# A change to a kernel

A Trainium2 kernel in raw Bass. Each change is traced through the code before it is run; then its result is given, and at the end why.

## The inputs

From the reference program:

~~~python
kernel_name = 'mk_xattn_seq_d2_seqx_r4_999e5a'
~~~

The reference program's inputs, by name, type and shape:

~~~text
x: float32 [1, 2048, 256]
ctx_768: float32 [1, 1601, 192]
L0_xattn_W_proj: float32 [192, 256]
L0_xattn_b_proj: float32 [256]
L0_xattn_g_state: float32 [256]
L0_xattn_beta_state: float32 [256]
L0_xattn_g_input: float32 [256]
L0_xattn_beta_input: float32 [256]
L0_xattn_g_out: float32 [256]
L0_xattn_beta_out: float32 [256]
L0_xattn_W_u: float32 [512, 256]
L0_xattn_b_u: float32 [256]
L0_xattn_W_r: float32 [512, 256]
L0_xattn_b_r: float32 [256]
L0_xattn_W_n: float32 [512, 256]
L0_xattn_b_n: float32 [256]
L1_xattn_ln1_g: float32 [256]
L1_xattn_ln1_b: float32 [256]
L1_xattn_ln2_g: float32 [256]
L1_xattn_ln2_b: float32 [256]
L1_xattn_ln3_g: float32 [256]
L1_xattn_ln3_b: float32 [256]
L1_xattn_sa_wq: float32 [256, 256]
L1_xattn_sa_bq: float32 [256]
L1_xattn_sa_wk: float32 [256, 256]
L1_xattn_sa_bk: float32 [256]
L1_xattn_sa_wv: float32 [256, 256]
L1_xattn_sa_bv: float32 [256]
L1_xattn_sa_wo: float32 [256, 256]
L1_xattn_sa_bo: float32 [256]
L1_xattn_ca_wq: float32 [256, 256]
L1_xattn_ca_bq: float32 [256]
L1_xattn_ca_wk: float32 [256, 192]
L1_xattn_ca_bk: float32 [256]
L1_xattn_ca_wv: float32 [256, 192]
L1_xattn_ca_bv: float32 [256]
L1_xattn_ca_wo: float32 [256, 256]
L1_xattn_ca_bo: float32 [256]
L1_xattn_mlp_w1: float32 [1024, 256]
L1_xattn_mlp_b1: float32 [1024]
L1_xattn_mlp_w2: float32 [256, 1024]
L1_xattn_mlp_b2: float32 [256]
~~~

## The kernel

This version passes the check below. Parts that the changes do not touch are left out, as marked.

~~~python
from contextlib import ExitStack
import numpy as np
import concourse.bass as bass
from concourse import mybir
F32 = mybir.dt.float32
F32R = mybir.dt.float32r
I32 = mybir.dt.int32
ALU = mybir.AluOpType
ACT = mybir.ActivationFunctionType
AX = mybir.AxisListType.X
P = 128
T = 2048
L = 1601
D = 256
CTX = 192
KC = CTX // 2
TILES = T // P
CHUNK = 512
CHUNKS = T // CHUNK
TPC = CHUNK // P
LT = -(-L // P)
LLAST = L - (LT - 1) * P
HEADS, HD = 16, 16
GROUPS = 4
GH = HEADS // GROUPS
GP = GROUPS // 2
HID = 4 * D
# ... lines 28 to 30 left out
NPART = 2
ROWS = 3 * HD
SROW = ROWS
NROW = ROWS + NPART
HALF = 64
LPAD = L + 3
QBLOCK = (0, 0, 1)
KBLOCK = (0, 1, 0)
HP = HEADS // 2
QLOADS = 2 * len(QBLOCK)
QSLOADS = QLOADS + 2
KLOADS = 2 * len(KBLOCK)
BOUND = 32.0 / SCALE
AMGM = 64.0
# ... lines 45 to 51 left out
ROWS1 = ["L1_xattn_sa_bv", "L1_xattn_sa_bo", "L1_xattn_ca_bo", "L1_xattn_mlp_b2"]
# ... lines 53 to 70 left out
class Map:
    def __init__(self, nc, start, end):
        self.nc, self.at, self.end = nc, start, end
    def region(self, nbytes):
        off = self.at
        self.at += -(-nbytes // 32) * 32
        assert self.at <= self.end, (self.at, self.end)
        return off
    def put(self, name, shape, dt, off):
        return self.nc.alloc_sbuf_tensor_at(name, shape, dt, offset=off)
    def new(self, name, shape, dt):
        return self.put(name, shape, dt, self.region(int(np.prod(shape[1:])) * 4))
class Chain:
    def __init__(self, eng, sem):
        self.eng, self.sem, self.base, self.n = eng, sem, 0, 0
# ... lines 86 to 98 left out
def build(nc, ctx, d, out):
    def sem(name):
        return ctx.enter_context(nc.semaphore(name))
# ... lines 102 to 107 left out
    X = m.new("X", [P, TILES, D], F32)
    small = m.new("small", [P, 256], F32)
    flag = m.new("flag", [1, 3], I32)
    oKST = m.region(HP * T * 4)
    oV = m.region(TILES * HEADS * 32 * 4)
    oQST = m.region(HP * CHUNK * 4)
    oP = m.region(4 * 2 * CHUNK * 4)
    oON = m.region(GROUPS * CHUNK * 4 + 2 * CHUNK * 4)
    oREC = m.region(CHUNK * 4)
    oWOP = m.region(GROUPS * D * 4)
    oXH = m.region(TPC * D * 4 + 2 * CHUNK * 4)
    Rp = m.new("Rp", [HEADS, NPART, CHUNK], F32)
    oW1 = m.region(2 * HID * 4)
    oSCR = m.region(8 * CHUNK * 4)
    stack = m.put("stack", [P, HP * T], F32, oKST)
    KST = [stack[:, 0:HP * n].rearrange("p (h n) -> p h n", h=HP) for n in (T, LPAD)]
# ... lines 124 to 129 left out
    REC = m.put("REC", [P, CHUNK], F32, oREC)
# ... lines 131 to 134 left out
    W2 = m.put("W2", [P, HID // P, D], F32, oKST + -(-HP * LPAD * 4 // 32) * 32)
    HIDT = m.put("HIDT", [P, HID // P, CHUNK], F32, oSCR)
    s = Map(nc, oSCR, m.at)
    SQ = s.new("SQ", [P, 2, CHUNK], F32)
# ... lines 139 to 167 stand in the diff
    E1 = m.put("E1", [P, D], F32, oWOP + D * 4)
    E2 = m.put("E2", [P, D], F32, oWOP + 2 * D * 4)
    PS = ctx.enter_context(nc.psum_tensor("PS", [P, 8, CHUNK], F32))
    flat = PS[:, :, :].rearrange("p b n -> p (b n)")
    qd = [nc.dram_tensor(f"q_parts_{a}", [NPART, D, T], F32, kind="Internal").ap() for a in range(2)]
    kd = [nc.dram_tensor(f"k_parts_{a}", [NPART, D, (T, L)[a]], F32, kind="Internal").ap() for a in range(2)]
    sd = [nc.dram_tensor(f"shift_{a}", [NPART, HEADS, T], F32, kind="Internal").ap() for a in range(2)]
    od = nc.dram_tensor("ones_rows", [NPART, HP * T], F32, kind="Internal").ap()
    vd = nc.dram_tensor("v_cross", [P, LT * HEADS * 32], F32, kind="Internal").ap()
    def col(name, c=0):
        i = 2 * COLS.index(name) + c
        return cols[:, i:i + 1]
    def row(name):
        if name in ROWS0:
            return rows0[:, ROWS0.index(name), :]
        return rows1[:, ROWS1.index(name), :]
    BRH, NEGM, NEGR, SUM0, RS0, STAT, AG, NVAR, NA, NB, NY, NI = 0, 2, 4, 6, 8, 10, 40, 50, 54, 58, 62, 66
    KM, KMT, NCF, QM, QMT, TB, FM, MX = 70, 80, 82, 84, 92, 94, 97, 128
    AGX, NYX = 192, 224
# ... lines 187 to 193 stand in the diff
        l0_scores l0_negmax l0_exp l0_pT l0_pT_taken l0_routed l0_hat l0_hatT l0_concat
        l0_gates l0_rtanh l0_ubiased l0_utanh l0_rps l0_candps l0_candz l0_cand l0_x1
        ln1_hat ln1_T ln1_taken qkv_unit v_unit_taken out_stored end_stored""".split()
    S = {n: sem(n) for n in names}
    s_ctx = [sem(f"ctx_loaded{i}") for i in range(len(pieces(L)))]
    s_xt = [sem(f"xt_loaded{i}") for i in range(2)]
    per = """scores exp pv heads paired decided sums sums_taken normed y y_taken hat hT hc unit unit_taken gelu mlp
        mlp_taken out_ready flag_row flag wop""".split()
    A = [{n: sem(f"{('self', 'cross')[a]}_{n}") for n in per} for a in range(2)]
# ... lines 203 to 209 stand in the diff
    KEYS = (T, L)
    def key_rows(a, kt):
        return min(P, KEYS[a] - kt * P)
    CK, SQK, CQ = 0, 2 * CHUNKS, 6 * CHUNKS
    def numbered(entries):
        out, u = [], 0
        for e in entries:
            out.append((None if e[0] in ("norm", "T", "shift") else u,) + e)
            u += e[0] not in ("norm", "T", "shift")
        return out
    pcs = pieces(L)
    stage1 = ([("tokF", n, w, mm) for n, w in pcs for mm in range(2)] + [("tokT", kt, 0, 0) for kt in range(LT)])
    for i, (n, w) in enumerate(pcs):
        stage1 += [("k", n, w, mm) for mm in range(2)]
# ... lines 224 to 239 stand in the diff
        if kind in ("k", "q"):
# ... lines 241 to 252 stand in the diff
    def wait_parts_stored(eng, n, kind=""):
        for mm in range(2):
            eng.wait_ge(S[f"{kind}parts_stored{mm}"], 16 * n)
    def events(a, first):
        NK = NKS[a]
# ... lines 258 to 281 left out
    def _(sp):
        sp.dma_start(WPJ[:], d["Wproj"].rearrange("(c p) n -> p c n", p=KC)).then_inc(S["wproj_loaded"], 16)
# ... lines 284 to 288 left out
        for i in range(len(ROWS0)):
            sp.dma_start(rows0[:, i, :], d["rows0"][i, :].partition_broadcast(P)).then_inc(S["const_loaded"], 16)
            if i == 0:
                for j, n in enumerate(("cak", "cav")):
                    sp.dma_start(CAKV[:, j], d[n].rearrange("(c p) n -> p c n", p=KC)).then_inc(S["cakv_loaded"], 16)
        sp.dma_start(headsum[:], d["headsum"]).then_inc(S["const_loaded"], 16)
        sp.dma_start(od, d["ones"]).then_inc(S["ones_copied"], 16)
        sp.dma_start(ident[:], d["ident"]).then_inc(S["const_loaded"], 16)
        sp.dma_start(spread[:], d["spread"]).then_inc(S["const_loaded"], 16)
        for i in range(2):
            sp.dma_start(XT[:, i], d["xT"].rearrange("(c p) t -> p c t", p=P)[:, :, i * P:(i + 1) * P]) \
                .then_inc(s_xt[i], 16)
        sp.dma_start(X[:], d["x"].rearrange("(n p) d -> p n d", p=P)).then_inc(S["x_loaded"], 16)
        for i, n in enumerate(("Wu", "Wr", "Wn")):
            sp.dma_start(W0[:, i], d[n].rearrange("(c p) n -> p c n", p=P)).then_inc(S["w0_loaded"], 16)
        for i in range(len(ROWS1)):
            sp.dma_start(rows1[:, i, :], d["rows1"][i, :].partition_broadcast(P)).then_inc(S["rows1_loaded"], 16)
# ... lines 306 to 316 stand in the diff
                for b, part in enumerate(QBLOCK):
                    rows = qd[a][part, g * GH * HD:(g + 1) * GH * HD, bass.ds(c * CHUNK, CHUNK)] \
                        .rearrange("(j two d) n -> two d j n", two=2, d=HD)
                    for odd in range(2):
                        at_ = odd * HALF + b * HD
                        sp.dma_start(QST[at_:at_ + HD, 2 * g:2 * g + 2, :], rows[odd]).then_inc(s_to, 16)
            def load_shift(c, g, s_to):
                rows = sd[a][:, g * GH:(g + 1) * GH, bass.ds(c * CHUNK, CHUNK)] \
                    .rearrange("r (j two) n -> two r j n", two=2)
                for odd in range(2):
                    sp.dma_start(QST[odd * HALF + SROW:odd * HALF + NROW, 2 * g:2 * g + 2, :], rows[odd]) \
# ... lines 328 to 353 stand in the diff
                sp.wait_ge(S["v_cross_stored"], 16)
                for g in range(GROUPS):
                    last = (CHUNKS - 1) * GROUPS * NKS[0] + (g + 1) * NKS[0]
# ... lines 357 to 359 left out
                    for b, part in enumerate(KBLOCK):
                        rows = kd[1][part, g * GH * HD:(g + 1) * GH * HD, :] \
                            .rearrange("(j two d) n -> two d j n", two=2, d=HD)
                        for odd in range(2):
                            at_ = odd * HALF + b * HD
                            sp.dma_start(KST[1][at_:at_ + HD, 2 * g:2 * g + 2, 0:L], rows[odd]) \
                                .then_inc(s_kst[1][g], 16)
                    load_q(0, g, s_qst[1][g])
                    load_shift(0, g, s_qst[1][g])
                    if g % 2:
                        sp.wait_ge(A[0]["pv"], last)
                        sp.dma_start(V[:, 0:LT, (g - 1) * GH:(g + 1) * GH, :],
                                     vd.rearrange("p (k h e) -> p k h e", k=LT, h=HEADS)
                                     [:, :, (g - 1) * GH:(g + 1) * GH, :]).then_inc(s_vst[g // 2], 16)
            def general(f):
                _, c0, n = DECIDES[f]
                sp.wait_ge(A[a]["flag"], decision(f)[2])
                bounded = sp.value_load(flag[0:1, f:f + 1], min_val=0, max_val=1)
                def one(c):
                    for g in range(GROUPS):
                        if g:
                            sp.wait_ge(G[f]["max"], (c * GROUPS + g) * GH * TPC)
                        load_q(c0 + c, g, G[f]["q"])
                    sp.wait_ge(G[f]["split"], c + 1)
# ... lines 384 to 406 left out
            else:
                sp.dma_start(W2[:], d["w2T"].rearrange("(c p) n -> p c n", p=P)).then_inc(S["w2_loaded"], 16)
# ... lines 409 to 412 left out
            sp.wait_ge(S["shift_stored"], 16 * CHUNKS * (a + 1))
# ... lines 414 to 423 left out
    def _(gp):
        gp.memset(V[:], 1.0).then_inc(S["v_cleared"], 1)
        def store_parts(u, dst, n, w, mm, place=None):
            buffer, stored, _ = part_buffer(u if place is None else place)
            gp.wait_ge(S["parts_ready"], u + 1)
            gp.sem_inc(S["pool_stepped"], 1)
            gp.dma_start(dst[:, mm * P:(mm + 1) * P, bass.ds(n, w)].rearrange("r p n -> p r n"),
                         buffer[:, :, 0:w]).then_inc(stored, 16)
        def store_shift(i, a, n):
            gp.wait_ge(S["shift_ready"], i + 1)
            gp.sem_inc(S["pool_stepped"], 1)
            gp.dma_start(sd[a][:, :, bass.ds(n, CHUNK)].rearrange("r h n -> h r n"), Rp[:]) \
                .then_inc(S["shift_stored"], 16)
        for i, (n, w) in enumerate(pieces(L)):
            for mm in range(2):
                store_parts(CK + 2 * i + mm, kd[1], n, w, mm)
# ... lines 440 to 446 stand in the diff
            store_shift(i, 0, i * CHUNK)
        with gp.Fori(0, CHUNKS) as c:
            for mm in range(2):
                store_parts(CQ + 2 * c + mm, qd[1], c * CHUNK, CHUNK, mm, CQ + mm)
            store_shift(CHUNKS + c, 1, c * CHUNK)
        with gp.Fori(0, CHUNKS - 1) as c:
            for tt in range(TPC):
                gp.wait_ge(A[1]["out_ready"], c * TPC + tt + 1)
                gp.sem_inc(S["pool_stepped"], 1)
                gp.dma_start(out[bass.ds((c * TPC + tt) * P, P), :], XH[:, tt, :]) \
                    .then_inc(S["out_stored"], 16)
        gp.wait_ge(S["out_stored"], 16 * (TILES - TPC))
    @block.scalar
    def _(act):
        act.wait_ge(S["cols_loaded"], 16)
        for c in range(2):
            act.mul(sm(BRH + c), col("L0_xattn_b_r", c), 0.5).then_inc(S["half_bias"], 1)
        act.wait_ge(S["half_bias"], 2)
        def split(u, bank, w, mm, bias):
            wait(act, S["parts_ready"], u - 1)
            buffer, stored, before = part_buffer(u)
            wait(act, stored, 16 * before)
            wait(act, S["norms"], u // 2)
            act.activation(buffer[:, 1, 0:w], PS[:, bank, 0:w], ACT.Identity, bias=bias)
            act.activation(buffer[:, 0, 0:w].bitcast(F32R), PS[:, bank, 0:w], ACT.Identity, bias=bias)
            act.activation(SQ[:, mm, 0:w], PS[:, bank, 0:w], ACT.Square, bias=bias).then_inc(S["squares"], 1)
        split_unit = CK
        for u, kind, n, w, mm in stage1:
            if kind == "tokF":
                act.wait_ge(S["ctx_unit"], u + 1)
                act.activation(tokF[:, mm, n:n + w], PS[:, u % 4, 0:w], ACT.Identity,
                               bias=col("L0_xattn_b_proj", mm)).then_inc(S["ctx_taken_act"], 1)
# ... lines 479 to 482 left out
        def h_taken(i):
            act.wait_ge(S["ln1_T"], i + 1)
            for c in range(2):
# ... lines 486 to 491 stand in the diff
                wait(act, S["l0_pT"], 4 * i)
                act.activation(PR[:], flat[:, 0:L], ACT.Exp, bias=sm(NEGM + par), scale=SCALE0,
                               accum_out=sm(SUM0 + par)).then_inc(S["l0_exp"], 1)
            if gates:
                act.wait_ge(S["l0_gates"], i - 1)
                wait(act, S["l0_rps"], i - 2)
                for c in range(2):
                    ins = act.activation(TR[:, c, :], PS[:, 7, c * P:(c + 1) * P], ACT.Tanh,
                                         bias=sm(BRH + c), scale=0.5)
                ins.then_inc(S["l0_rtanh"], 1)
            if exp:
                for k in range(4):
                    act.wait_ge(S["l0_pT"], 4 * i + k + 1)
                    if k < 3:
                        act.copy(PT[:, 4 * k:4 * k + 4, :].rearrange("p k q -> p (k q)"), PS[:, 4 + k % 2, :]) \
# ... lines 507 to 512 stand in the diff
                                             + 2 * [("L0_xattn_g_input", "L0_xattn_beta_input")]):
                    ins = act.activation(CF[:, 1 - par, k, :], PS[:, 4, k * P:(k + 1) * P], ACT.Identity,
                                         scale=col(g_, k % 2), bias=col(b_, k % 2))
                ins.then_inc(S["l0_concat"], 1)
            if gates:
                act.wait_ge(S["l0_ubiased"], i - 1)
                act.activation(TU[:], UZ[:], ACT.Tanh, scale=0.5).then_inc(S["l0_utanh"], 1)
                act.wait_ge(S["l0_candz"], i - 1)
# ... lines 521 to 541 stand in the diff
            def gelu(q):
                act.wait_ge(at["unit_taken"], HID // P * (q + 1))
                act.activation(HIDT[:], HIDT[:], ACT.Gelu).then_inc(at["gelu"], 1)
            def chunk(c, first):
                for t in range(steps):
                    kr = key_rows(a, t % NK)
                    for half in range(2):
                        h = (c * steps + t) * 2 + half
                        act.wait_ge(at["scores"], h + 1)
                        if half == 0:
                            wait(act, at["pv"], c * steps + t - 1)
                            if a == 1 and first and t < 2:
                                act.wait_ge(A[0]["pv"], CHUNKS * GROUPS * NKS[0] - 1 + t)
# ... lines 555 to 583 left out
    def _(pe):
        def norm(i, w, bank, halves=range(2)):
            pe.wait_ge(S["squares"], 2 * (i + 1))
            for mm in halves:
                ins = pe.matmul(PS[0:HEADS, bank, 0:w], headsum[:, mm, :], SQ[:, mm, 0:w],
                                start=(mm == 0), stop=(mm == 1))
            if 1 in halves:
                ins.then_inc(S["norms"], 1)
        pe.wait_ge(S["wproj_loaded"], 16)
        for u, kind, n, w, mm in stage1:
            if kind == "norm":
                if n == 0:
                    pe.wait_ge(S["const_loaded"], 16 * (3 + len(ROWS0)))
                wait(pe, S["norms_taken"], n)
                norm(n, w, 6)
                continue
            if u >= 4:
                pe.wait_ge(*taken(stage1, u - 4, 0))
# ... lines 602 to 605 left out
            bank = u % 4
# ... lines 607 to 619 left out
        pe.wait_ge(S["squares"], SQK)
        pe.wait_ge(S["norms_taken"], CHUNKS)
        pe.wait_ge(S["w0_loaded"], 48)
        def h_transposed(i, par):
            pe.wait_ge(S["ln1_hat"], i + 1)
# ... lines 625 to 632 stand in the diff
                    for c in range(2):
                        ins = pe.matmul(PS[:, b, 0:w], XT[:, par, c, :], tokF[:, c, n:n + w],
                                        start=(c == 0), stop=(c == 1))
                ins.then_inc(S["l0_scores"], 1)
            if routed:
                pe.wait_ge(S["l0_pT_taken"], 4 * i)
                wait(pe, S["l0_candz"], i - 2)
# ... lines 640 to 655 left out
            if scores:
                pe.wait_ge(S["l0_exp"], i + 1)
                for k in range(4):
                    if k >= 2:
                        pe.wait_ge(S["l0_pT_taken"], 4 * i + k - 1)
                    for kt in range(4 * k, min(4 * k + 4, LT)):
                        kr = key_rows(1, kt)
# ... lines 663 to 668 stand in the diff
                    pe.wait_ge(S["l0_pT_taken"], 4 * i + 3)
                for k in range(4):
# ... lines 671 to 676 stand in the diff
                    ins = pe.matmul(PS[:, 6, 0:D], RPS[:, c, :] if c < 2 else CF[:, par, c, :],
                                    W0[:, 2, c, :], start=(c == 0), stop=(c == 3))
                ins.then_inc(S["l0_candps"], 1)
            if norm1:
                if scores:
                    pe.wait_ge(S["l0_pT_taken"], 4 * i + 4)
                elif i == TILES:
                    pe.wait_ge(S["l0_pT_taken"], 4 * TILES)
# ... lines 685 to 726 stand in the diff
            def decide(f):
                row_ready = decision(f)[0]
                pe.wait_ge(A[DECIDES[f][0]]["flag_row"], row_ready)
# ... lines 730 to 736 stand in the diff
                bounded = pe.value_load(flag[0:1, f:f + 1], min_val=0, max_val=1)
                def one(c):
                    for g in range(GROUPS):
                        pe.wait_ge(G[f]["q"], 16 * QLOADS * (c * GROUPS + g + 1))
                        for j in range(GH):
                            for tt in range(TPC):
                                if g or j or tt:
                                    pe.wait_ge(G[f]["max"], (c * GROUPS + g) * GH * TPC + j * TPC + tt)
# ... lines 745 to 752 left out
                    pe.wait_ge(G[f]["max"], (c + 1) * GROUPS * GH * TPC)
                    for tt in range(TPC):
                        ins = pe.matmul(PS[0:HEADS, 4, tt * P:(tt + 1) * P], sm(MX + tt * HEADS, HEADS),
                                        ident[:], start=True, stop=True)
                    ins.then_inc(G[f]["rows"], 1)
# ... lines 758 to 765 stand in the diff
                    else:
                        with pe.Fori(0, n_chunks) as c:
                            one(c)
                    pe.wait_ge(G[f]["split"], n_chunks)
                    if f < 2:
                        pe.wait_ge(G[f]["q"], 16 * GROUPS * (QLOADS * n_chunks + QSLOADS))
                if f == 1:
                    pe.sem_inc(at["decided"], 1)
            decide(a)
            general(a)
            def scores(c, n, first):
                h = c * steps * 2 + n
                t, half = n // 2, n % 2
                g, kt = t // NK, t % NK
                kr = key_rows(a, kt)
# ... lines 781 to 786 stand in the diff
                    pe.wait_ge(s_qst[a][g], 16 * QSLOADS * (c + 1))
                wait(pe, at["exp"], h - 1 if n < 2 else h - 2)
                if a == 1 and first and n < 2:
                    pe.wait_ge(A[0]["exp"], 2 * CHUNKS * GROUPS * NKS[0] - 1 + n)
# ... lines 791 to 797 left out
            def pv(c, t):
                g, kt = t // NK, t % NK
# ... lines 800 to 803 left out
                if kt == 0:
                    wait(pe, at["heads"], c * GROUPS + g)
                    if a == 1 and c == 0 and g == 0:
                        pe.wait_ge(A[0]["heads"], CHUNKS * GROUPS)
# ... lines 808 to 946 left out
    def _(ve):
        ch = Chain(ve, S["dve_chain"])
# ... lines 949 to 961 left out
        def stats(src, i, link):
            ve.sem_inc(S["dve_stepped"], 1)
            link(ve.bn_stats(sm(STAT + 6 * i, 6), src))
            ve.sem_inc(S["dve_stepped"], 1)
            link(ve.bn_aggr(sm(AG + 2 * i, 2), sm(STAT + 6 * i, 6)))
        def two(dst, src, link):
            link(ve.tensor_copy(dst[0].bitcast(F32R), src))
            return ve.tensor_tensor(dst[1].bitcast(F32R), src, dst[0], ALU.subtract)
        def parts(i, w, mm):
            u = 2 * i + mm
            hi, lo = (PARTS[:, mm, r, 0:w] for r in range(NPART))
            ve.tensor_tensor(SQ[:, mm, 0:w], lo, lo, ALU.mult).then_inc(S["squares"], 1)
            ve.wait_ge(S["squares"], u + 1)
# ... lines 975 to 977 left out
        def lower_parts(u, w, mm):
            ve.wait_ge(S["squares"], u + 1)
# ... lines 980 to 988 stand in the diff
                ch(ve.tensor_reduce(sm(KMT + a, 1, HEADS), sm(KM + 4 * a, 4, HEADS), AX, ALU.max))
                ch(ve.tensor_scalar(sm(NCF + a, 1, HEADS), sm(KMT + a, 1, HEADS), -1.0 / (2 * AMGM), None,
                                    ALU.mult))
        def shift_rows(j):
            wait(ve, S["shift_stored"], 16 * j)
            two([Rp[:, r, :] for r in range(NPART)], R[:], ch).then_inc(S["shift_ready"], 1)
            ve.wait_ge(S["shift_ready"], j + 1)
        def q_norm(i, n, bank):
            ve.wait_ge(S["norms"], i + 1)
            ch(ve.tensor_scalar(R[:], PS[0:HEADS, bank, :], sm(NCF + 1, 1, HEADS), -AMGM / 2,
                                ALU.mult, ALU.add))
            ve.tensor_reduce(small[0:HEADS, bass.ds(QM + n, 1)], PS[0:HEADS, bank, :], AX, ALU.max) \
                .then_inc(S["norms_taken"], 1)
            ve.wait_ge(S["norms_taken"], i + 1)
            shift_rows(CHUNKS + n)
        def v_features(n, kr):
            return V[0:kr, n, :, :].rearrange("p (b r) (q e) -> p b (r q) e", r=2, e=HD)[:, :, 0:4:3, :]
        ve.wait_ge(S["const_loaded"], 16 * (3 + len(ROWS0)))
        split_unit, took = CK, 0
        for u, kind, n, w, mm in stage1:
# ... lines 1009 to 1013 left out
            if kind in ("tokT", "v"):
                ve.wait_ge(S["ctx_unit"], u + 1)
                kr = key_rows(1, n)
                if kind == "tokT":
                    ve.tensor_tensor(tokT[0:kr, n, :], PS[0:kr, u % 4, 0:D], row("L0_xattn_b_proj")[0:kr],
                                     ALU.add).then_inc(S["ctx_taken_dve"], 1)
                else:
                    if n == 0:
                        ve.wait_ge(S["v_cleared"], 1)
                    ve.tensor_tensor(v_features(n, kr), PS[0:kr, u % 4, 0:D].rearrange("p (b r e) -> p b r e", r=2, e=HD),
                                     row("L1_xattn_ca_bv")[0:kr].rearrange("p (b r e) -> p b r e", r=2, e=HD),
                                     ALU.add).then_inc(S["ctx_taken_dve"], 1)
                took += 1
        ve.wait_ge(S["ctx_taken_dve"], took)
        def x_stats():
            ve.wait_ge(S["x_loaded"], 16)
            for i in range(TILES):
                ins = ve.bn_stats(sm(96 + 6 * i, 6), X[:, i, :])
            ch(ins)
            for i in range(TILES):
# ... lines 1034 to 1039 stand in the diff
                ch(ve.tensor_reduce(sm(NEGR + par), flat[:, 0:L], AX, ALU.max, negate=True))
                ve.tensor_scalar(sm(NEGM + par), sm(NEGR + par), SCALE0, None, ALU.mult) \
                    .then_inc(S["l0_negmax"], 1)
# ... lines 1043 to 1053 left out
            if routed:
                ve.tensor_scalar(XHS[:, 1 - par, 1, :], E1[:], sm(AG + 2), sm(NY + 1), ALU.subtract, ALU.mult)
                ve.tensor_scalar(XHS[:, 1 - par, 0, :], X[:, bass.ds(i - 1, 1), :].rearrange("p o d -> p (o d)"),
                                 small[:, bass.ds(AGX + 2 * (i - 1), 1)], small[:, bass.ds(NYX + i - 1, 1)],
                                 ALU.subtract, ALU.mult).then_inc(S["l0_hat"], 1)
                ve.wait_ge(S["l0_hat"], i)
            if norm1:
                if not routed:
                    ve.wait_ge(S["ln1_T"], i - 5)
# ... lines 1063 to 1068 stand in the diff
                    .then_inc(S["l0_ubiased"], 1)
                ve.wait_ge(S["l0_ubiased"], i - 1)
                ch(ve.tensor_scalar(RPS[:], TR[:], 0.5, 0.5, ALU.mult, ALU.add))
                ve.tensor_tensor(RPS[:], RPS[:], CF[:, par, 0:2, :], ALU.mult).then_inc(S["l0_rps"], 1)
                ve.wait_ge(S["l0_rps"], i - 1)
            if finish:
# ... lines 1075 to 1077 left out
                ve.tensor_tensor(xt, E2[:], row("L0_xattn_beta_out"), ALU.add).then_inc(S["l0_x1"], 1)
                ve.wait_ge(S["l0_x1"], i - 2)
                stats(xt, 2, ch)
            if gates:
                ve.wait_ge(S["l0_candps"], i - 1)
                ve.tensor_tensor(CZ[:], PS[:, 6, 0:D], row("L0_xattn_b_n"), ALU.add) \
                    .then_inc(S["l0_candz"], 1)
                ve.wait_ge(S["l0_candz"], i - 1)
                ve.wait_ge(S["l0_cand"], i - 1)
                xt = X[:, bass.ds(i - 2, 1), :].rearrange("p o d -> p (o d)")
                ch(ve.tensor_tensor(E2[:], CD[:], xt, ALU.subtract))
                ch(ve.scalar_tensor_tensor(out=E2[:], in0=TU[:], scalar=1.0, in1=E2[:],
                                           op0=ALU.add, op1=ALU.mult))
# ... lines 1091 to 1135 stand in the diff
                _, c0, n = DECIDES[f]
                _, column_ready, made = decision(f)
                ve.wait_ge(S["norms_taken"], (3 + a) * CHUNKS if f != 1 else 4 * CHUNKS - 1)
# ... lines 1139 to 1146 left out
            def general(f):
                bounded = ve.value_load(flag[0:1, f:f + 1], min_val=0, max_val=1)
                gch = Chain(ve, G[f]["chain"])
                def one(c):
# ... lines 1151 to 1159 left out
                    ve.wait_ge(G[f]["rows"], c + 1)
                    two([Rp[:, r, :] for r in range(NPART)], PS[0:HEADS, 4, :], gch).then_inc(G[f]["split"], 1)
                    ve.wait_ge(G[f]["split"], c + 1)
# ... lines 1163 to 1197 left out
            def divide(c, g, half, a=a, at=at):
                u = c * GP + g // 2
                part = REC[:, half * D:(half + 1) * D]
# ... lines 1201 to 1309 left out
            before = ch.n
# ... lines 1311 to 1322 left out
def kernel(**inputs):
# ... lines 1324 to 1346 left out
        for half in range(2):
            headsum[p, half, 8 * half + p // HD] = 1.0
        spread[p ^ HD, p] = 1.0
    ones = _np.ones((NPART, HP * T), _np.float32)
# ... lines 1351 to 1361 left out
~~~

## The check

Each version is built for the chip and then run in the instruction-level simulator with its race detector on. The run must end, and the outputs must be finite and agree with the reference within bounds. A version can fail by a data race, a semaphore race, a deadlock, NaN or inf, wrong values, a read of memory that it has not written, or a refusal by the build. The simulator fills memory that was never written with NaN and refuses most reads of bytes that still belong to an earlier tile.

## Change 1, to the kernel above

~~~diff
--- before.py
+++ after.py
@@ -139,29 +139,30 @@
     PARTS = s.new("PARTS", [P, 2, NPART, CHUNK], F32)
     R = s.new("R", [HEADS, CHUNK], F32)
     CAWQ = s.new("CAWQ", [P, 2, D], F32)
-    NQ = m.put("NQ", [HEADS, CHUNKS, CHUNK], F32, oON)
-    KPARTS = m.put("KPARTS", [P, 2, NPART, CHUNK], F32, oON + CHUNKS * CHUNK * 4)
-    assert CHUNKS * CHUNK * 4 + 2 * NPART * CHUNK * 4 <= oXH - oON
+    NQ = [m.put(f"NQ{n}", [HEADS, CHUNK], F32, oQST + (5 + n) * CHUNK * 4 if n < CHUNKS - 1 else oON)
+          for n in range(CHUNKS)]
+    KPARTS = m.put("KPARTS", [P, 2, NPART, CHUNK], F32, oW1)
     hF = m.put("hF", [P, 2, T], F32, oP)
     SAW = m.put("SAW", [P, 3, 2, D], F32, oXH)
     s = Map(nc, oKST, oV)
     ctxT = s.new("ctxT", [KC, 2, L], F32)
+    WPJ = s.new("WPJ", [KC, 2, D], F32)
+    CAKV = s.new("CAKV", [KC, 2, 2, D], F32)
+    assert s.at >= oKST + 2 * T * 4
     tokF = s.new("tokF", [P, 2, L], F32)
     tokT = s.new("tokT", [P, LT, D], F32)
-    WPJ = s.new("WPJ", [KC, 2, D], F32)
-    CAKV = s.new("CAKV", [KC, 2, 2, D], F32)
     PR = s.new("PR", [P, L], F32)
     PT = s.new("PT", [P, LT, P], F32)
     rows0 = s.new("rows0", [P, len(ROWS0), D], F32)
-    s = Map(nc, oQST, oP)
+    s = Map(nc, oQST, oQST + 5 * CHUNK * 4)
     CF = s.new("CF", [P, 2, 4, P], F32)
     XT = s.new("XT", [P, 2, 2, P], F32)
-    XHS = s.new("XHS", [P, 2, 2, D], F32)
     RPS = s.new("RPS", [P, 2, P], F32)
     TR = s.new("TR", [P, 2, P], F32)
     TU = s.new("TU", [P, D], F32)
     W0 = m.put("W0", [P, 3, 4, D], F32, oON)
-    XH1 = m.put("XH1", [P, 2, D], F32, oW1)
+    XH1 = m.put("XH1", [P, 2, D], F32, oXH + 6 * D * 4)
+    XHS = m.put("XHS", [P, 2, 2, D], F32, oXH + 8 * D * 4)
     UZ = m.put("UZ", [P, D], F32, oREC)
     CZ = m.put("CZ", [P, D], F32, oREC + D * 4)
     CD = m.put("CD", [P, D], F32, oWOP)
@@ -187,7 +188,7 @@
     def sm(o, n=1, p=P):
         return small[0:p, o:o + n]
     names = """const_loaded x_loaded w0_loaded wproj_loaded cakv_loaded cols_loaded rows1_loaded
-        saw_loaded w1_loaded w2_loaded v_cleared ones_copied ones_loaded half_bias dve_chain dve_stepped
+        saw_loaded w1_loaded w2_loaded v_cleared ones_copied half_bias dve_chain dve_stepped
         pool_stepped ctx_unit ctx_taken_act ctx_taken_dve parts_ready parts_stored0 parts_stored1
         k_parts_stored0 k_parts_stored1 squares norms norms_taken shift_ready shift_stored
         v_cross_stored
@@ -203,7 +204,8 @@
     maxima = "q scores max rows split stored chain".split()
     G = [{n: sem(f"{f}_exact_{n}") for n in maxima} for f in ("self", "cross", "last")]
     DECIDES = ((0, 0, CHUNKS), (1, 0, CHUNKS - 1), (1, CHUNKS - 1, 1))
-    s_kst = [[sem(f"k_stack{a}_{g}") for g in range(GROUPS)] for a in range(2)]
+    s_kst = [[sem(f"k_stack0_0_{n}") for n in range(CHUNKS)] + [sem(f"k_stack0_{g}") for g in range(1, GROUPS)],
+             [sem(f"k_stack1_{g}") for g in range(GROUPS)]]
     s_vst = [sem(f"v_cross_loaded{g}") for g in range(GP)]
     s_qst = [[sem(f"q_stack{a}_{g}") for g in range(GROUPS)] for a in range(2)]
     NKS = (TILES, LT)
@@ -224,16 +226,22 @@
         stage1 += [("v", kt, 0, 0) for kt in range(LT * i // len(pcs), LT * (i + 1) // len(pcs))]
         stage1 += [("norm", i, w, 0)]
     stage1 = numbered(stage1)
-    stage3 = []
+    stage3, taken3, done3 = [], [], []
     for n in range(CHUNKS):
-        stage3 += [("q", n * CHUNK, CHUNK, mm) for mm in range(2)]
-        if n == 0:
-            stage3 += [("T", i, 0, 0) for i in range(TILES - 2, TILES)]
-        stage3 += [("k", n * CHUNK, CHUNK, 0), ("norm", CHUNKS + 2 * n, CHUNK, 0), ("k", n * CHUNK, CHUNK, 1)]
         vs = [("v", kt, 0, 0) for kt in range(n * TPC, (n + 1) * TPC)]
-        k_norm_ = [("norm", CHUNKS + 2 * n + 1, CHUNK, 0)]
-        stage3 += vs + k_norm_ if n + 1 < CHUNKS else k_norm_ + [("shift", 0, 0, 0)] + vs
-    stage3 = numbered(stage3)
+        ks, qs = ([(kind, n * CHUNK, CHUNK, mm) for mm in range(2)] for kind in "kq")
+        norms = [("norm", CHUNKS + 2 * n + i, CHUNK, 0) for i in range(2)]
+        stage3.append([(10 * n + i,) + e for i, e in
+                       enumerate(ks + vs[:2] + qs[:1] + norms[:1] + qs[1:] + vs[2:] + norms[1:])])
+    counts = {"squares": 6 * CHUNKS - 4 * CHUNKS, "v_unit_taken": 0, "norms_taken": CHUNKS}
+    for e in sum(stage3, []):
+        name = {"v": "v_unit_taken", "norm": "norms_taken"}.get(e[1], "squares")
+        counts[name] += 1
+        taken3.append((S[name], counts[name]))
+        done3.append((done3[-1] if done3 else 0) + (e[1] != "norm"))
+    MIDDLE = 6
+    DENSE = {2 * TPC - 1: 0, 3 * TPC - 1: 1, 5 * TPC - 1: 3}
+    WITHIN = {TILES: stage3[2][:MIDDLE], TILES + 1: stage3[2][MIDDLE:]}
     def taken(plan, u, before):
         kinds = [e[1] for e in plan if e[0] is not None]
         kind = kinds[u]
@@ -241,12 +249,10 @@
             return S["squares"], before + sum(k in ("k", "q") for k in kinds[:u + 1])
         if kind == "tokF":
             return S["ctx_taken_act"], kinds[:u + 1].count("tokF")
-        if before:
-            return S["v_unit_taken"], kinds[:u + 1].count("v")
         return S["ctx_taken_dve"], sum(k in ("tokT", "v") for k in kinds[:u + 1])
     def part_buffer(u):
         i, mm = u // 2, u % 2
-        if CHUNKS <= i < 3 * CHUNKS and (i - CHUNKS) % 2:
+        if CHUNKS <= i < 3 * CHUNKS and (i - CHUNKS) % 2 == 0:
             return KPARTS[:, mm], S[f"k_parts_stored{mm}"], (i - CHUNKS) // 2
         n = i if i < CHUNKS else CHUNKS + (i - CHUNKS) // 2 if i < 3 * CHUNKS else i - CHUNKS
         return PARTS[:, mm], S[f"parts_stored{mm}"], n
@@ -306,11 +312,31 @@
         for i, n in enumerate(("saq", "sak", "sav")):
             sp.dma_start(SAW[:, i], d[n].rearrange("(c p) n -> p c n", p=P)).then_inc(S["saw_loaded"], 16)
         sp.dma_start(CAWQ[:], d["caq"].rearrange("(c p) n -> p c n", p=P)).then_inc(S["saw_loaded"], 16)
-        with sp.Fori(1, TILES // 2) as k:
-            for par in range(2):
-                sp.wait_ge(S["l0_scores"], 2 * k - 1 + par)
-                sp.dma_start(XT[:, par], d["xT"].rearrange("(c p) t -> p c t", p=P)
-                             [:, :, bass.ds((2 * k + par) * P, P)]).then_inc(s_xt[par], 16)
+        def load_ones(pairs, s_to):
+            for odd in range(2):
+                sp.dma_start(stack[odd * HALF + SROW:odd * HALF + NROW, pairs.start * T:pairs.stop * T],
+                             od[:, pairs.start * T:pairs.stop * T]).then_inc(s_to, 16)
+        def load_keys(g, cols_, s_to):
+            for b, part in enumerate(KBLOCK):
+                rows = kd[0][part, g * GH * HD:(g + 1) * GH * HD, cols_] \
+                    .rearrange("(j two d) n -> two d j n", two=2, d=HD)
+                for odd in range(2):
+                    at_ = odd * HALF + b * HD
+                    sp.dma_start(KST[0][at_:at_ + HD, 2 * g:2 * g + 2, cols_], rows[odd]).then_inc(s_to, 16)
+        def load_key_quarter(n):
+            wait_parts_stored(sp, n + 1, "k_")
+            load_keys(0, slice(n * CHUNK, (n + 1) * CHUNK), s_kst[0][n])
+        for i in range(2, TILES):
+            sp.wait_ge(S["l0_scores"], i - 1)
+            sp.dma_start(XT[:, i % 2], d["xT"].rearrange("(c p) t -> p c t", p=P)[:, :, i * P:(i + 1) * P]) \
+                .then_inc(s_xt[i % 2], 16)
+            if i == 2 * TPC + 2:
+                sp.wait_ge(S["ones_copied"], 16)
+                load_ones(range(0, 2), s_kst[0][0])
+                load_key_quarter(0)
+            if i == 3 * TPC + 2:
+                load_key_quarter(1)
+        load_key_quarter(2)
         for a in range(2):
             steps = GROUPS * NKS[a]
             def load_q(c, g, s_to):
@@ -328,26 +354,20 @@
                         .then_inc(s_to, 16)
             if a == 0:
                 sp.wait_ge(S["l0_x1"], TILES)
-                sp.wait_ge(S["ones_copied"], 16)
-                for odd in range(2):
-                    sp.dma_start(stack[odd * HALF + SROW:odd * HALF + NROW, :], od).then_inc(S["ones_loaded"], 16)
-                for n in range(CHUNKS):
-                    if n == 1:
-                        wait_parts_stored(sp, CHUNKS + 1)
-                        for g in range(GROUPS):
-                            load_q(0, g, s_qst[0][g])
-                    if n == CHUNKS - 1:
-                        sp.wait_ge(S["shift_stored"], 16)
-                        for g in range(GROUPS):
-                            load_shift(0, g, s_qst[0][g])
-                    wait_parts_stored(sp, n + 1, "k_")
-                    for b, part in enumerate(KBLOCK):
-                        rows = kd[0][part, :, n * CHUNK:(n + 1) * CHUNK] \
-                            .rearrange("(j two d) n -> two d j n", two=2, d=HD)
-                        for odd in range(2):
-                            at_ = odd * HALF + b * HD
-                            sp.dma_start(KST[0][at_:at_ + HD, :, n * CHUNK:(n + 1) * CHUNK], rows[odd]) \
-                                .then_inc(s_kst[0][n], 16)
+                wait_parts_stored(sp, CHUNKS + 1)
+                for g in range(2):
+                    load_q(0, g, s_qst[0][g])
+                sp.wait_ge(S["shift_stored"], 16)
+                for g in range(2):
+                    load_shift(0, g, s_qst[0][g])
+                load_key_quarter(CHUNKS - 1)
+                for g in range(1, GROUPS):
+                    load_ones(range(2 * g, 2 * g + 2), s_kst[0][CHUNKS + g - 1])
+                    load_keys(g, slice(0, T), s_kst[0][CHUNKS + g - 1])
+                sp.wait_ge(S["shift_stored"], 16 * CHUNKS)
+                for g in range(2, GROUPS):
+                    load_q(0, g, s_qst[0][g])
+                    load_shift(0, g, s_qst[0][g])
             else:
                 wait_parts_stored(sp, 2 * CHUNKS + 1)
                 sp.wait_ge(S["shift_stored"], 16 * (CHUNKS + 1))
@@ -440,7 +460,7 @@
         gp.wait_ge(S["ctx_taken_dve"], 2 * LT)
         gp.dma_start(vd, V[:, 0:LT].rearrange("p k h e -> p (k h e)")).then_inc(S["v_cross_stored"], 16)
         for i in range(CHUNKS):
-            for half, dst in enumerate((qd[0], kd[0])):
+            for half, dst in enumerate((kd[0], qd[0])):
                 for mm in range(2):
                     store_parts(SQK + 4 * i + 2 * half + mm, dst, i * CHUNK, CHUNK, mm)
         for i in range(CHUNKS):
@@ -486,6 +506,12 @@
                 ins = act.activation(hF[:, c, bass.ds(i * P, P)], PS[:, 5, (c + 1) * P:(c + 2) * P], ACT.Identity,
                                      scale=col("L1_xattn_ln1_g", c), bias=col("L1_xattn_ln1_b", c))
             ins.then_inc(S["ln1_taken"], 1)
+        def qkv(entries):
+            for u, kind, n, w, mm in entries:
+                if kind in ("k", "q"):
+                    act.wait_ge(S["qkv_unit"], done3[u])
+                    split(SQK + 4 * (n // CHUNK) + 2 * "kq".index(kind) + mm, u % 4, w, mm,
+                          col("L1_xattn_sa_b" + kind, mm))
         def l0(i, par, exp, routed, gates, norm1):
             if exp:
                 act.wait_ge(S["l0_negmax"], i + 1)
@@ -507,6 +533,7 @@
                             .then_inc(S["l0_pT_taken"], 1)
                     else:
                         act.copy(PT[0:LLAST, LT - 1, :], PS[0:LLAST, 5, 0:P]).then_inc(S["l0_pT_taken"], 1)
+            qkv(WITHIN.get(i, ()))
             if routed:
                 act.wait_ge(S["l0_hatT"], i)
                 for k, (g_, b_) in enumerate(2 * [("L0_xattn_g_state", "L0_xattn_beta_state")]
@@ -521,21 +548,10 @@
                 act.activation(CD[:], CZ[:], ACT.Tanh).then_inc(S["l0_cand"], 1)
             if norm1:
                 h_taken(i - 4)
-        for i in range(4):
-            l0(i, i % 2, True, i >= 1, i >= 2, False)
-        with act.Fori(2, TILES // 2) as k:
-            for par in range(2):
-                l0(2 * k + par, par, True, True, True, True)
-        for i in range(TILES, TILES + 2):
-            l0(i, i % 2, False, i < TILES + 1, True, True)
-        split_unit = SQK
-        for u, kind, n, w, mm in stage3:
-            if kind == "T":
-                h_taken(n)
-            if kind in ("k", "q"):
-                act.wait_ge(S["qkv_unit"], u + 1)
-                split(split_unit, u % 4, w, mm, col("L1_xattn_sa_b" + kind, mm))
-                split_unit += 1
+        for i in range(TILES + 4):
+            l0(i, i % 2, i < TILES, 1 <= i < TILES + 1, 2 <= i < TILES + 2, i >= 4)
+            if i in DENSE:
+                qkv(stage3[DENSE[i]])
         for a in range(2):
             NK, at = NKS[a], A[a]
             steps = GROUPS * NK
@@ -625,8 +641,27 @@
             for c in range(2):
                 ins = pe.transpose(PS[:, 5, (c + 1) * P:(c + 2) * P], XH1[:, par, c * P:(c + 1) * P], ident[:])
             ins.then_inc(S["ln1_T"], 1)
+        def qkv(entries):
+            for u, kind, n, w, mm in entries:
+                if u >= 4:
+                    pe.wait_ge(*taken3[u - 4])
+                if kind == "norm":
+                    norm(n, w, u % 4)
+                    continue
+                pe.wait_ge(S["ln1_taken"], (n + 1 if kind == "v" else n // P + TPC))
+                for c in range(2):
+                    if kind == "v":
+                        ins = pe.matmul(PS[:, u % 4, 0:D], hF[:, c, n * P:(n + 1) * P], SAW[:, 2, c, :],
+                                        start=(c == 0), stop=(c == 1))
+                    else:
+                        ins = pe.matmul(PS[:, u % 4, :], SAW[:, "qk".index(kind), c, mm * P:(mm + 1) * P],
+                                        hF[:, c, n:n + w], start=(c == 0), stop=(c == 1))
+                ins.then_inc(S["qkv_unit"], 1)
         def l0(i, par, turn, scores, routed, gates, norm1):
             if scores:
+                if i - 1 in DENSE:
+                    for u in range(10 * DENSE[i - 1] + 6, 10 * DENSE[i - 1] + 10):
+                        pe.wait_ge(*taken3[u])
                 pe.wait_ge(s_xt[par], 16 * (turn + 1))
                 wait(pe, S["l0_exp"], i)
                 for b, (n, w) in enumerate(pieces(L)):
@@ -663,6 +698,8 @@
                         ins = pe.transpose(PS[0:kr, 4 + k % 2, (kt % 4) * P:(kt % 4 + 1) * P],
                                            PR[:, kt * P:kt * P + kr], ident[:])
                     ins.then_inc(S["l0_pT"], 1)
+            if not gates or routed:
+                qkv(WITHIN.get(i, ()))
             if routed:
                 pe.wait_ge(S["l0_hat"], i)
                 if scores:
@@ -671,6 +708,8 @@
                     ins = pe.transpose(PS[:, 4, k * P:(k + 1) * P],
                                        XHS[:, 1 - par, k // 2, (k % 2) * P:(k % 2 + 1) * P], ident[:])
                 ins.then_inc(S["l0_hatT"], 1)
+            if gates and not routed:
+                qkv(WITHIN.get(i, ()))
             if gates:
                 pe.wait_ge(S["l0_rps"], i - 1)
                 for c in range(4):
@@ -685,42 +724,15 @@
                 else:
                     pe.wait_ge(S["ln1_taken"], i - 4)
                 h_transposed(i - 4, par)
-        for i in range(4):
-            l0(i, i % 2, i // 2, True, i >= 1, i >= 2, False)
-        with pe.Fori(2, TILES // 2) as k:
-            for par in range(2):
-                l0(2 * k + par, par, k, True, True, True, True)
-        for i in range(TILES, TILES + 2):
-            l0(i, i % 2, 0, False, i < TILES + 1, True, True)
-        pe.wait_ge(S["saw_loaded"], 64)
-        for u, kind, n, w, mm in stage3:
-            if kind == "T":
-                pe.wait_ge(S["ln1_taken"], n)
-                h_transposed(n, n % 2)
-                continue
-            if kind == "norm":
-                pe.wait_ge(S["norms_taken"], n)
-                norm(n, w, 6)
-                continue
-            if u == 0:
-                pe.wait_ge(S["l0_candz"], TILES)
-            if kind == "shift":
-                continue
-            if u >= 4:
-                pe.wait_ge(*taken(stage3, u - 4, SQK))
-            if kind == "q":
-                pe.wait_ge(S["ln1_taken"], n // P + TPC)
-            for c in range(2):
-                if kind == "v":
-                    ins = pe.matmul(PS[:, u % 4, 0:D], hF[:, c, n * P:(n + 1) * P], SAW[:, 2, c, :],
-                                    start=(c == 0), stop=(c == 1))
-                else:
-                    ins = pe.matmul(PS[:, u % 4, :], SAW[:, "qk".index(kind), c, mm * P:(mm + 1) * P],
-                                    hF[:, c, n:n + w], start=(c == 0), stop=(c == 1))
-            ins.then_inc(S["qkv_unit"], 1)
+        for i in range(TILES + 4):
+            if i == min(DENSE):
+                pe.wait_ge(S["saw_loaded"], 64)
+            l0(i, i % 2, i // 2, i < TILES, 1 <= i < TILES + 1, 2 <= i < TILES + 2, i >= 4)
+            if i in DENSE:
+                qkv(stage3[DENSE[i]])
         pe.wait_ge(S["squares"], CQ)
         pe.wait_ge(S["v_unit_taken"], TILES)
-        pe.wait_ge(S["ones_loaded"], 32)
+        pe.wait_ge(S["norms_taken"], 3 * CHUNKS)
         for a in range(2):
             NK, at = NKS[a], A[a]
             steps = GROUPS * NK
@@ -730,7 +742,8 @@
                 pe.matmul(PS[0:1, 7, 0:HEADS], sm(TB + f, 1, HEADS), ident[0:HEADS, 0:HEADS], start=True,
                           stop=True).then_inc(A[DECIDES[f][0]]["flag_row"], 1)
             def wait_k_stack(i):
-                pe.wait_ge(s_kst[a][i], 16 * KLOADS)
+                ones = 2 if a == 0 and i in (0, CHUNKS, CHUNKS + 1, CHUNKS + 2) else 0
+                pe.wait_ge(s_kst[a][i], 16 * (KLOADS + ones))
             def general(f):
                 n_chunks = DECIDES[f][2]
                 pe.wait_ge(at["flag"], decision(f)[2])
@@ -758,8 +771,8 @@
                 with pe.If(bounded < 1):
                     if f == 1:
                         pe.sem_inc(at["decided"], 1)
-                    for g in range(GROUPS):
-                        wait_k_stack(g)
+                    for i in range(len(s_kst[a])):
+                        wait_k_stack(i)
                     if f == 2:
                         pe.wait_ge(at["exp"], 2 * steps)
                         one(0)
@@ -781,6 +794,8 @@
                 if first and half == 0:
                     if a == 0 and g == 0 and kt % TPC == 0:
                         wait_k_stack(kt // TPC)
+                    if a == 0 and g > 0 and kt == 0:
+                        wait_k_stack(CHUNKS + g - 1)
                     if a == 1 and kt == 0:
                         wait_k_stack(g)
                 if kt == 0 and half == 0:
@@ -980,9 +995,9 @@
             hi, lo = (part_buffer(u)[0][:, r, 0:w] for r in range(NPART))
             ve.tensor_tensor(lo.bitcast(F32R), lo, hi, ALU.subtract).then_inc(S["parts_ready"], 1)
             ve.wait_ge(S["parts_ready"], u + 1)
-        def k_norm(i, a, n, w):
+        def k_norm(i, a, n, w, bank=6):
             ve.wait_ge(S["norms"], i + 1)
-            ve.tensor_reduce(sm(KM + 4 * a + n, 1, HEADS), PS[0:HEADS, 6, 0:w], AX, ALU.max) \
+            ve.tensor_reduce(sm(KM + 4 * a + n, 1, HEADS), PS[0:HEADS, bank, 0:w], AX, ALU.max) \
                 .then_inc(S["norms_taken"], 1)
             ve.wait_ge(S["norms_taken"], i + 1)
             if n == CHUNKS - 1:
@@ -1034,6 +1049,34 @@
                 ins = ve.bn_aggr(sm(AGX + 2 * i, 2), sm(96 + 6 * i, 6))
             ch(ins)
             rsqrt(TILES, ch, ag=AGX, y=sm(NYX, TILES), tmp=(128, 144, 160, 176))
+        def self_shift(c):
+            ch(ve.tensor_scalar(R[:], NQ[c][:], sm(NCF, 1, HEADS), -AMGM / 2, ALU.mult, ALU.add))
+            shift_rows(c)
+        def qkv(entries):
+            for u, kind, n, w, mm in entries:
+                if kind == "norm" and n % 2 == 0:
+                    c = (n - CHUNKS) // 2
+                    k_norm(n, 0, c, w, u % 4)
+                    if c == CHUNKS - 1:
+                        self_shift(0)
+                elif kind == "norm":
+                    c = (n - CHUNKS) // 2
+                    ve.wait_ge(S["norms"], n + 1)
+                    ch(ve.tensor_copy(NQ[c][:], PS[0:HEADS, u % 4, :]))
+                    ve.tensor_reduce(sm(QM + c, 1, HEADS), PS[0:HEADS, u % 4, :], AX, ALU.max) \
+                        .then_inc(S["norms_taken"], 1)
+                    ve.wait_ge(S["norms_taken"], n + 1)
+                elif kind == "v":
+                    ve.wait_ge(S["qkv_unit"], done3[u])
+                    if n == 0:
+                        ve.wait_ge(S["v_cross_stored"], 16)
+                        ve.wait_ge(S["rows1_loaded"], 16 * len(ROWS1))
+                    ve.tensor_tensor(v_features(n, P),
+                                     PS[:, u % 4, 0:D].rearrange("p (b r e) -> p b r e", r=2, e=HD),
+                                     row("L1_xattn_sa_bv").rearrange("p (b r e) -> p b r e", r=2, e=HD),
+                                     ALU.add).then_inc(S["v_unit_taken"], 1)
+                else:
+                    lower_parts(SQK + 4 * (n // CHUNK) + 2 * "kq".index(kind) + mm, w, mm)
         def l0(i, par, scores, routed, gates, finish, norm1):
             if scores:
                 ve.wait_ge(S["l0_scores"], i + 1)
@@ -1063,6 +1106,7 @@
                 ve.tensor_scalar(XH1[:, par, :], X[:, bass.ds(i - 4, 1), :].rearrange("p o d -> p (o d)"),
                                  sm(AG + 4), sm(NY + 2), ALU.subtract, ALU.mult).then_inc(S["ln1_hat"], 1)
                 ve.wait_ge(S["ln1_hat"], i - 3)
+            qkv(WITHIN.get(i, ()))
             if gates:
                 ve.wait_ge(S["l0_rtanh"], i - 1)
                 ve.tensor_tensor(UZ[:], PS[:, 7, D:2 * D], row("L0_xattn_b_u"), ALU.add) \
@@ -1091,45 +1135,10 @@
                 ch(ve.scalar_tensor_tensor(out=E2[:], in0=E2[:], scalar=0.5, in1=xt,
                                            op0=ALU.mult, op1=ALU.add))
                 stats(E2[:], 0, ch)
-        for i in range(4):
-            l0(i, i % 2, True, i >= 1, i >= 2, i >= 3, False)
-        per_tile = 27
-        before = ch.n
-        with ve.Fori(2, TILES // 2) as k:
-            for par in range(2):
-                ch.base, ch.n = before + (2 * k + par - 4) * per_tile, 0
-                l0(2 * k + par, par, True, True, True, True, True)
-                assert ch.n == per_tile, ch.n
-        ch.base, ch.n = 0, before + (TILES - 4) * per_tile
-        for i in range(TILES, TILES + 4):
-            l0(i, i % 2, False, i < TILES + 1, i < TILES + 2, i < TILES + 3, True)
-        def self_shift(c):
-            ch(ve.tensor_scalar(R[:], NQ[:, c, :], sm(NCF, 1, HEADS), -AMGM / 2, ALU.mult, ALU.add))
-            shift_rows(c)
-        split_unit = SQK
-        for u, kind, n, w, mm in stage3:
-            if kind == "shift":
-                self_shift(0)
-            if kind == "norm" and n % 2 == 1:
-                k_norm(n, 0, (n - CHUNKS) // 2, w)
-            elif kind == "norm":
-                c = (n - CHUNKS) // 2
-                ve.wait_ge(S["norms"], n + 1)
-                ch(ve.tensor_copy(NQ[:, c, :], PS[0:HEADS, 6, :]))
-                ve.tensor_reduce(sm(QM + c, 1, HEADS), PS[0:HEADS, 6, :], AX, ALU.max) \
-                    .then_inc(S["norms_taken"], 1)
-                ve.wait_ge(S["norms_taken"], n + 1)
-            if kind == "v":
-                ve.wait_ge(S["qkv_unit"], u + 1)
-                if n == 0:
-                    ve.wait_ge(S["v_cross_stored"], 16)
-                    ve.wait_ge(S["rows1_loaded"], 16 * len(ROWS1))
-                ve.tensor_tensor(v_features(n, P), PS[:, u % 4, 0:D].rearrange("p (b r e) -> p b r e", r=2, e=HD),
-                                 row("L1_xattn_sa_bv").rearrange("p (b r e) -> p b r e", r=2, e=HD),
-                                 ALU.add).then_inc(S["v_unit_taken"], 1)
-            if kind in ("k", "q"):
-                lower_parts(split_unit, w, mm)
-                split_unit += 1
+        for i in range(TILES + 4):
+            l0(i, i % 2, i < TILES, 1 <= i < TILES + 1, 2 <= i < TILES + 2, 3 <= i < TILES + 3, i >= 4)
+            if i in DENSE:
+                qkv(stage3[DENSE[i]])
         for a in range(2):
             NK, at = NKS[a], A[a]
             def decide(f):
~~~

### Trace

1. Hunks in order.
- Layout: `NQ` becomes four tiles (three in QST's tail, one at `oON`). `KPARTS` goes to `oW1`, `XH1` to `oXH+6144`, `XHS` to `oXH+8192`. `WPJ`/`CAKV` go ahead of `tokF`.
- Semaphores: `ones_loaded` is dropped and `s_kst[0]` grows to 7.
- Plan: `stage3` is nested per chunk, with `taken3`, `done3`, `DENSE`, `WITHIN`. `part_buffer` parity is flipped.
- SP: XT loads are unrolled, with key quarters inside; ones and keys are loaded per group; q and shift for groups 2 and 3 come late.
- Pool: k parts are stored before q parts.
- ACT, PE, DVE: `qkv` is placed inside an unrolled `l0`, norms move to bank `u % 4`, and the `wait_k_stack` counts change.

2. Layout in bytes.
- The `oQST` map: CF 4096, XT 2048, RPS, TR, TU 1024 each = 9216, under the limit 10240. NQ0..2 fill 10240..16384, exactly QST's end.
- `oXH` has 8192: SAW takes 0..6144 and XH1 6144..8192. XHS, 4096 bytes, covers `Rp` exactly.
- KPARTS is 8192, exactly the `oW1` region.
- ctxT is 12832, WPJ ends at 14880, CAKV at 18976. The assertion needs 16384 and holds. The map's total is unchanged by the reordering.

3. Does XHS collide with Rp? XHS is last written and transposed at i=16. Rp is first written by `self_shift(0)` in chunk 3, after i=19, behind `ve.wait_ge(S["norms"], i + 1)`. PE performs that norm after its i=16 transposes, and matmuls complete in program order. Closed.

4. Does NQ3 at `oON` hit W0 (12288 bytes there)? PE reads W0 last at i=17. NQ3 is written after norm 11, a later PE matmul that DVE waits for. NQ0..2 are in space no visible l0 buffer owns. SP writes groups 0 and 1 of QST (bytes 0..8192) after `l0_x1 >= 16`, when the CF, XT, RPS and TR reads have fed the last result. Groups 2 and 3 (8192..16384) are loaded only after `sp.wait_ge(S["shift_stored"], 16 * CHUNKS)`, so all four NQ reads are done. Closed.

5. Can ones and key quarter 0 overwrite layer-0 data? Pairs 0 and 1 cover bytes 0..16384: ctxT, WPJ and part of CAKV. SP arrives at i=10 after `l0_scores >= 9`, and PE used those operands in stage 1. tokF begins at 18976. Groups 1..3 overwrite tokF, tokT, PR, PT and rows0, but only after `l0_x1 >= 16`, whose instruction itself reads `beta_out`. Closed.

6. Plan numbers. Each chunk is k0 k1 v v q0 normK q1 v v normQ, entries 10n..10n+9. Eight non-norm units increment `qkv_unit`, and `done3` counts exactly those. Execution order is chunk 0 after i=7, 1 after i=11, 2 within i=16 and 17, 3 after i=19, the same on three engines. `counts` starts with squares 24-16=8, matching SQK=8, and norms_taken 4.

7. `part_buffer`: for split u=8+4n (k), u//2=4+2n, difference even, so KPARTS with n earlier stores. For q, u//2=5+2n gives PARTS with 4+n earlier stores. Pool's `(kd[0], qd[0])` uses the same numbering. Could SP pass 16*(n+1) on partial increments of two stores? The next split waits for the previous store's full count first, so two never overlap. Closed.

8. Chunk 0 by hand.
- ACT k0 (u=8) needs norms>=4, k1 the same; squares reach 10.
- PE entry 4 (q0, bank 0) waits squares 9. Entry 5 normK (bank 1) waits squares 10 twice over.
- ACT q0 (u=10) waits norms>=5, which normK gives without needing q0's split. DVE lowers q0, then reduces normK.
- PE q1 waits v0 taken; v3 waits q0's squares 11; normQ waits norms_taken 5 and squares 12. ACT q1 needs norms>=5.
No cycle appears. Chunk 1's k0 needs norms>=6, so SQ is not overwritten early.

9. Banks 0..3 are shared with scores. Before chunk 0, PE has waited `l0_exp >= 8` inside l0(7), and Exp follows the DVE max through `l0_negmax`. Before scores of tile 8, PE waits `taken3[6..9]`, one entry in each bank; the same at 12 with entries 16..19. Chunk 2 starts after `l0_exp >= 16`. After chunk 3, attention scores follow squares 24, v_unit_taken 16 and the new `norms_taken >= 12`, which protects the last norm's bank 3. The PSUM page of the Trainium skill says any two engines on one bank and quadrant collide; these waits keep them apart.

10. Does hF arrive in time? k of chunk n waits `ln1_taken >= n//P+TPC`: 4, 8, 12, 16. ACT takes tile i-4 in l0(i), so 4 after i=7, 8 after i=11, 12 after i=15, 16 after i=19. Closed.

11. WITHIN at i=16: DVE produces hat and XH1 before its qkv; PE runs qkv before the hat transposes; ACT runs it before the concat. No entry needs the postponed work. At i=17 PE runs qkv before candps, while DVE runs it before `l0_rtanh` is consumed; ACT's rtanh wants `l0_gates`, whose PE matmul is in left-out lines before qkv or in none printed after it. Nothing printed closes a loop.

12. XT and SP. Tile i waits scores i-1, so slot i%2 is free; `turn = i // 2` matches `s_xt`. At i=10 SP blocks on k quarter 0 before loading tile 11. Scores>=9 means PE has issued tile 8 after dense chunk 0, so the store needs only Pool. Quarter 1 at i=14 is likewise past i=11. Quarter 2 comes after tile 15 is loaded. Closed.

13. Key waits: index 0 gets 2 ones + 6 keys = 8 DMAs, indices 1..3 get 6, indices 4..6 get 8; `wait_k_stack` asks for exactly these. Scores use kt//4 for g=0 and CHUNKS+g-1 at kt=0 otherwise. All rows 48..49 still receive ones over all eight pairs, so KST[1] keeps them.

14. V at i=7 is overwritten after `v_cross_stored >= 16`, and rows1 is waited for. XH1 slots: tile 14 waits ln1_T>=13 and tile 15 waits 14, past the tiles two earlier. PE's tail waits ln1_taken 14 and 15, which ACT's extended loop provides. The chain count now runs straight on, with no rebasing needed.

15. Two matters are left out. W1's load must follow KPARTS; SP waits for all k stores before leaving its a=0 opening. The calls of `self_shift(1..3)` are unseen, and SP now needs them before q groups 2 and 3. The old NQ lay over the region at `oON` named for the head outputs, which suggests these calls already came early; the printed lines show no cycle.

16. Weighing: no printed line yields a fault. The riskiest new access is the qkv use of banks 0..3 between score tiles, closed by `pe.wait_ge(*taken3[u])` before tiles 8 and 12 and by `norms_taken >= 12` at the end. The remaining risk is a hang through the hidden shift calls. The forecast is a pass.

Verdict before the run: it passes the check (chance of passing: 80 in 100).

### Result

The version passed the check. It also gave the right result on a Trainium2 chip.

## Why change 1 passed

A near version failed with a semaphore race:

~~~text
SemaphoreRace: Activation (I-1411) waits for semaphore $151 qkv_unit >= 5, which can be met by PE (I-4762) (incremented it to 3), PE (I-4765) (incremented it to 4), PE (I-4769) (incremented it to 5) and also by PE (I-4762) (incremented it to 3), PE (I-4765) (incremented it to 4), PE (I-4774) (incremented it to 6): on hardware the wait may pass after either.
~~~

From that version to this one:

~~~diff
--- before.py
+++ after.py
@@ -227,5 +227,5 @@
         stage1 += [("norm", i, w, 0)]
     stage1 = numbered(stage1)
-    stage3, taken3 = [], []
+    stage3, taken3, done3 = [], [], []
     for n in range(CHUNKS):
         vs = [("v", kt, 0, 0) for kt in range(n * TPC, (n + 1) * TPC)]
@@ -239,4 +239,5 @@
         counts[name] += 1
         taken3.append((S[name], counts[name]))
+        done3.append((done3[-1] if done3 else 0) + (e[1] != "norm"))
     MIDDLE = 6
     DENSE = {2 * TPC - 1: 0, 3 * TPC - 1: 1, 5 * TPC - 1: 3}
@@ -509,5 +510,5 @@
             for u, kind, n, w, mm in entries:
                 if kind in ("k", "q"):
-                    act.wait_ge(S["qkv_unit"], u + 1)
+                    act.wait_ge(S["qkv_unit"], done3[u])
                     split(SQK + 4 * (n // CHUNK) + 2 * "kq".index(kind) + mm, u % 4, w, mm,
                           col("L1_xattn_sa_b" + kind, mm))
@@ -647,5 +648,4 @@
                 if kind == "norm":
                     norm(n, w, u % 4)
-                    pe.sem_inc(S["qkv_unit"], 1)
                     continue
                 pe.wait_ge(S["ln1_taken"], (n + 1 if kind == "v" else n // P + TPC))
@@ -1068,5 +1068,5 @@
                     ve.wait_ge(S["norms_taken"], n + 1)
                 elif kind == "v":
-                    ve.wait_ge(S["qkv_unit"], u + 1)
+                    ve.wait_ge(S["qkv_unit"], done3[u])
                     if n == 0:
                         ve.wait_ge(S["v_cross_stored"], 16)
~~~

The easiest place to break is the `qkv_unit` count, because norm entries sit between matmul units. PE now raises it only by `ins.then_inc(S["qkv_unit"], 1)` on the last matmul of a k, q or v unit. A norm runs `norm(n, w, u % 4)` and then `continue`. Consumers wait for `done3[u]`, which skips norms: in chunk 0 k0, k1, v0, v1, q0 give 1 to 5, the norm adds nothing, and q1, v2, v3 give 6 to 8.

The near version kept the count dense with `pe.sem_inc(S["qkv_unit"], 1)` after each norm, and waited for `u + 1`. The message shows Activation's wait for 5 met through I-4769 (to 5), or without it through I-4774 (to 6). Likely I-4769 is q0's matmul and I-4774 the standalone increment after normK; the message does not name them so.

The deciding rule comes from the Trainium skill's PSUM page: an increment on a sequencer instruction can fire while the matmul is in flight, whereas one attached to the matmul fires on completion. Matmuls also complete in program order, so the count of completed units identifies the unit. That version's chip run is not run.

The trace in hindsight. The forecast was right.

Step 6 came closest to the deciding point, counting eight units per chunk and matching `done3` to them. It did not ask which kind of instruction raises `qkv_unit`, and step 16 named bank sharing as the riskiest access instead. Step 9's waits on `taken3` before tiles 8 and 12 do protect the banks.

Step 11 rests on left-out lines for `l0_gates`, and step 15 guesses where `self_shift(1..3)` is called. The passing run settles that neither hangs in the simulator, and the chip run gave the right result.

To carry over. When bookkeeping entries are interleaved with matmul units counted on one semaphore, check that every increment a wait does not count is ordered after that wait or after the increments it counted. Increments attached to completing matmuls, with consumers that count only those, give this here; padding the count with a standalone `sem_inc` that nothing orders so does not.
